# A change to a kernel

A Trainium2 kernel in raw Bass. Each change is traced through the code before it is run; then its result is given, and at the end why.

## The inputs

From the reference program:

~~~python
kernel_name = 'mk_decoder_preln_d1_seqx_r4_f1fa40'
~~~

The reference program's inputs, by name, type and shape:

~~~text
x: float32 [8, 256, 512]
ctx_2048: float32 [8, 256, 512]
mask_Bx1x2048_fk1: float32 [8, 1, 512]
L0_attn_W_qkv: float32 [8192, 512]
L0_attn_W_z: float32 [4096, 512]
L0_attn_W_b: float32 [32, 512]
L0_attn_W_a: float32 [32, 512]
L0_attn_conv_w: float32 [8192, 1, 4]
L0_attn_dt_bias: float32 [32]
L0_attn_A_log: float32 [32]
L0_attn_norm_w: float32 [128]
L0_attn_W_out: float32 [512, 4096]
L0_xattn_Wq: float32 [256, 256]
L0_xattn_bq: float32 [256]
L0_xattn_Wk: float32 [256, 256]
L0_xattn_bk: float32 [256]
L0_xattn_Wv: float32 [256, 256]
L0_xattn_bv: float32 [256]
L0_ffn_W1: float32 [2048, 512]
L0_ffn_W2: float32 [512, 2048]
L0_ffn_W3: float32 [2048, 512]
~~~

## The kernel

This version passes the check below. Parts that the changes do not touch are left out, as marked.

~~~python
from contextlib import ExitStack
import numpy as np
import concourse.bass as bass
from concourse import mybir
F32 = mybir.dt.float32
F32R = mybir.dt.float32r
F16 = mybir.dt.float16
ALU = mybir.AluOpType
ACT = mybir.ActivationFunctionType
AX_X = mybir.AxisListType.X
P = 128
BATCH, SEQ, HID = 8, 256, 512
# ... lines 13 to 15 left out
HK, PV, TAPS = 16, 2, 4
NV = HK * PV
CHUNKS = 2 + 2 * PV
WIN = 512
# ... lines 20 to 27 left out
class Section:
# ... lines 29 to 32 left out
    def is_first(self):
        return isinstance(self.head, int) and self.head * NSEC + self.k == 0
class Event:
    def __init__(self, sem, per_round):
        self.sem, self.n = sem, per_round
    def wait(self, eng, rnd, idx):
        if isinstance(rnd, Section):
            eng.wait_ge(self.sem, rnd.head * (NSEC * self.n) + (rnd.k * self.n + idx + 1))
        else:
            eng.wait_ge(self.sem, rnd * self.n + (idx + 1))
    def wait_before(self, eng, rnd):
        if isinstance(rnd, Section):
            if not rnd.is_first():
                self.wait(eng, rnd + -1, self.n - 1)
        elif not isinstance(rnd, int) or rnd > 0:
            eng.wait_ge(self.sem, rnd * self.n)
# ... lines 49 to 55 left out
    def sem(self, name):
        return self.nc.alloc_semaphore(name)
    def event(self, name, per_round=1):
        return Event(self.sem(name), per_round)
def layernorm_transposed(nc, tag, x_all, cols, xh, xl, load=None):
    with ExitStack() as ctx:
# ... lines 62 to 68 left out
        loaded = m.sem(tag + "loaded")
# ... lines 70 to 140 left out
def gates(nc, xh, xl, wab_d, gate_const, cols, beta, decay):
    with ExitStack() as ctx:
# ... lines 143 to 150 left out
        sp = m.sb("gate_sp", [P, TILES, NV])
# ... lines 152 to 155 left out
        loaded, split, product, taken, turned, copied, step, astep = (m.sem(n) for n in (
# ... lines 157 to 163 left out
        def _(pe):
            pe.wait_ge(split, 2)
            for w in range(NSEC):
# ... lines 167 to 169 left out
                for k in range(KT):
                    for a, b in ((wh, xh), (wl, xh), (wh, xl)):
                        mm = pe.matmul(wide[w % 2][0:2 * NV, :], a[:, k, :], b[:, k, w * WIN:(w + 1) * WIN],
# ... lines 173 to 175 left out
            for i in range(TILES):
                pe.wait_ge(taken, i * P // WIN + 1)
                pe.transpose(bank[i // 8][:, (i % 8) * 2 * NV:(i % 8 + 1) * 2 * NV], gt[:, i * P:(i + 1) * P],
                             cols["ident"][0:2 * NV, 0:2 * NV]).then_inc(turned, 1)
        @block.vector
        def _(dve):
            dve.wait_ge(loaded, 16)
# ... lines 183 to 195 left out
            dve.reciprocal(beta[:, :, :], eb[:, :, :]).then_inc(step, 1)
# ... lines 197 to 203 left out
        def _(act):
            act.preload_act_table_set(LOG_EXP)
            for w in range(NSEC):
                act.wait_ge(product, w + 1)
                act.activation(gt[:, w * WIN:(w + 1) * WIN], wide[w % 2][0:2 * NV, :], ACT.Copy).then_inc(taken, 1)
            for j in range(2):
                act.wait_ge(turned, 8 * (j + 1))
                act.activation(g[:, j * 8:(j + 1) * 8, :], bank[j][:, :].rearrange("p (i h) -> p i h", i=8),
                               ACT.Copy).then_inc(copied, 1)
            act.wait_ge(copied, 2)
            act.activation(eb[:, :, :], g[:, :, 0:NV], ACT.Exp, scale=-1.0).then_inc(astep, 1)
# ... lines 215 to 218 left out
            act.activation(sp[:, :, :], sp[:, :, :], ACT.Ln, bias=cols["one"]).then_inc(astep, 1)
def delta_net(nc, y_all, xh, xl, w_d, conv_w, cols, kmask, lmask, half_mask, mgt, beta, decay):
    with ExitStack() as ctx:
        m = Memory(nc, ctx)
        NM = 2 * PV
        WC = KT * P
        KEY, QUERY, VALUE, GATE = 0, 1, 2, 2 + PV
# ... lines 226 to 267 left out
        E = {}
# ... lines 269 to 280 left out
        ident, ident16, ones = cols["ident"], cols["ident16"], cols["ones"]
# ... lines 282 to 295 left out
        def pe_project(pe, t, bp, j, hk_w, s, half):
# ... lines 297 to 309 left out
            for k in (2 * half, 2 * half + 1):
                for a, b in ((w_hi, xh), (w_hi, xl), (w_lo, xh)):
                    mm = pe.matmul(pj[j % 2][:, :], a[:, j, k * P:(k + 1) * P],
                                   b[:, k, bp * WIN:(bp + 1) * WIN], start=(n == 0), stop=(n == 3 * KT - 1))
                    n += 1
            if half == 1:
                mm.then_inc(E["pj" if j < GATE else "pz"].sem, 1)
        def pe_norms(pe, t):
            E["ksq"].wait(pe, t, 0)
            pe.matmul(ms[0][:, :], ones, ksq[:, :], start=True, stop=True).then_inc(E["kssp"].sem, 1)
        def pe_kq(pe, t, i):
# ... lines 321 to 327 left out
            pe.matmul(bank[:, 0:SEQ], kn[:, o:o + P], right[:, o:o + SEQ], start=True, stop=False,
                      skip_group_check=True)
            pe.matmul(bank[:, SEQ:TRI], kn[:, o + P:o + SEQ], right[:, o + P:o + SEQ], start=False, stop=True,
                      skip_group_check=True).then_inc(E["kq"].sem, 1)
# ... lines 332 to 343 left out
        def pe_values(pe, s, c):
# ... lines 345 to 347 left out
            for q in range(NM):
                o = (q // PV) * SEQ + c * P
                mm = pe.transpose(pj[c][:, mat(q)], cv[VALUE + q % PV][:, o:o + P], ident)
            mm.then_inc(E["vt"].sem, 1)
        def pe_out_norms(pe, s, p, more):
# ... lines 353 to 355 left out
            pe.matmul(ms[p][:, :], ones, osq[p][:, :], start=True, stop=True).then_inc(E["oss"].sem, 1)
        def pe_y(pe, s, hk, i, bank_read):
# ... lines 358 to 366 left out
            for p in range(PV):
                for a, b in ((g_hi, wo_hi), (g_hi, wo_lo), (g_lo, wo_hi)):
                    mm = pe.matmul(pj[i % 2][:, :], a[p][:, i * P:(i + 1) * P], b[:, p, :], start=(n == 0),
                                   stop=(n == 3 * PV - 1))
                    n += 1
            mm.then_inc(E["y"].sem, 1)
        def pe_first(pe, s, c, after_out):
# ... lines 374 to 378 left out
            for q in range(NM):
                mm = pe.matmul(tu_bank[c][:, mat(q)], u_i[c][:, mat(q)], ident16, start=(q == 0),
                               stop=(q == NM - 1), skip_group_check=True)
            mm.then_inc(E["t0"].sem, 1)
        def pe_x(pe, s, lv, c, after_out):
# ... lines 384 to 386 left out
            for q in range(NM):
                mm = pe.matmul(xp[c][:, half(q)], a_n[:, c, mat(q)], runs(t_i[c][:, mat(q)], lv),
                               start=(q == 0), stop=(q == NM - 1), skip_group_check=True)
            mm.then_inc(E["xp"].sem, 1)
        def pe_tu(pe, s, lv, c):
            E["xm"].wait(pe, s, 2 * (lv - 1) + c)
            x = x_l[c][lv - 1]
            if lv < LEVELS - 1:
# ... lines 395 to 397 left out
                for q in range(NM):
                    mm = pe.matmul(tu_bank[c][:, half(NM + q)], x[:, mat(q)], runs(u_i[c][:, mat(q)], lv, 1),
                                   start=False, stop=(q == NM - 1), skip_group_check=True)
            else:
                for q in range(NM):
                    mm = pe.matmul(tu_bank[c][:, mat(q)], x[:, mat(q)], u_i[c][:, mat(q)], start=(q == 0),
                                   stop=(q == NM - 1), skip_group_check=True)
            mm.then_inc(E["tu"].sem, 1)
        def pe_group(pe, bank, left, right, event):
            for q in range(NM):
                mm = pe.matmul(bank[:, mat(q)], left(q), right[:, mat(q)], start=(q == 0), stop=(q == NM - 1),
                               skip_group_check=True)
            mm.then_inc(E[event].sem, 1)
        def pe_section(pe, s, bp, hk, prev, nxt):
# ... lines 412 to 474 left out
            for p in range(PV):
                for bl in range(2):
# ... lines 477 to 480 left out
                    mm = pe.matmul(xp[p][:, o + P:o + SEQ], delta[1][:, mat(q)],
                                   b_t[:, q, SEQ:TRI], start=False, stop=True, skip_group_check=True)
                mm.then_inc(E["op"].sem, 1)
# ... lines 484 to 486 left out
        def pe_prologue(pe):
            first = Section(0, 0)
# ... lines 489 to 492 left out
            E["kss"].wait(pe, first, 0)
# ... lines 494 to 502 left out
        def act_conv(act, t, j):
# ... lines 504 to 513 left out
            act.activation(cv[j][:, :], pj[j % 2][:, :], ACT.Copy,
                           scale=conv_t[:, j * TAPS + TAPS - 1:(j + 1) * TAPS])\
               .then_inc(E["c3"].sem, 1)
        def act_gate(act, s, p):
            E["pz"].wait(act, s, p)
            E["sz"].wait_before(act, s)
            act.activation(ez[p][:, :], pj[p][:, :], ACT.Exp, scale=-1.0).then_inc(E["ez"].sem, 1)
            E["g2"].wait_before(act, s)
            act.activation(sz[p][:, :], pj[p][:, :], ACT.Copy).then_inc(E["zc"].sem, 1)
        def act_sigmoid(act, s, p):
# ... lines 524 to 526 left out
            act.activation(ez[p][:, :], ez[p][:, :], ACT.Exp, scale=-1.0).then_inc(E["rz"].sem, 1)
# ... lines 528 to 532 left out
        def act_norms(act, t):
            E["kss"].wait(act, t, 0)
            act.activation(krn[:, :], krn[:, :], ACT.Ln, scale=SS_SCALE).then_inc(E["kln"].sem, 1)
# ... lines 536 to 538 left out
        def act_out_norms(act, s, p):
# ... lines 540 to 543 left out
            act.activation(gat[p][:, :], gat[p][:, :], ACT.Exp, scale=-0.5).then_inc(E["ors"].sem, 1)
# ... lines 545 to 548 left out
        def act_round_gated(act, s, p):
            E["g2"].wait(act, s, p)
            act.activation(g_hi[p][:, :], gat[p][:, :], ACT.Copy).then_inc(E["ghi"].sem, 1)
        def act_section(act, s, bp, hk, prev, nxt):
# ... lines 553 to 557 left out
            for c in range(2):
                E["vt"].wait(act, s, c)
                act.activation(v_t[:, c, :], pj[c][:, :], ACT.Copy).then_inc(E["vc"].sem, 1)
# ... lines 561 to 563 left out
            for c in range(2):
# ... lines 565 to 567 left out
                act.activation(t_i[c], tu_bank[c][:, :], ACT.Copy).then_inc(E["tc"].sem, 1)
            if nxt:
                act_conv(act, s + 1, KEY)
            for lv in range(1, LEVELS):
                for c in range(2):
# ... lines 573 to 577 left out
                    else:
                        act.activation(u_f[:, c, :], tu_bank[c][:, :], ACT.Copy).then_inc(E["uc"].sem, 1)
# ... lines 580 to 584 left out
                if lv == 4:
                    E["vc"].wait(act, s, 0)
                    act.activation(v_r[:, :], v_t[:, 0, :], ACT.Copy).then_inc(E["vr"].sem, 1)
# ... lines 588 to 590 left out
            act.activation(d0[:, :], xp[0][:, :], ACT.Copy).then_inc(E["d0"].sem, 1)
# ... lines 592 to 598 left out
            act.activation(d0[:, :], xp[0][:, :], ACT.Copy).then_inc(E["d0"].sem, 1)
            act_sigmoid(act, s, 1)
        def act_prologue(act):
            first = Section(0, 0)
# ... lines 603 to 689 left out
        def dve_gated(dve, s):
            for p in range(PV):
                E["ors"].wait(dve, s, p)
                dve.scalar_tensor_tensor(out=gat[p][:, :], in0=xp[p][:, :], scalar=cols["norm_w"], in1=gat[p][:, :],
# ... lines 694 to 717 left out
        def dve_section(dve, s, bp, hk, prev, nxt):
# ... lines 719 to 726 left out
            for lv in range(1, LEVELS):
                if lv in (5, 6) and prev:
                    dve_y(dve, s + -1, prev[1], 2 * lv - 9)
                for c in range(2):
# ... lines 731 to 733 left out
                    keep = half_mask[:, lv - 1, :].rearrange("p (n i) -> p n i", i=1 << lv).unsqueeze(1)
                    dve.tensor_tensor(out, of, keep.to_broadcast([P, NM, P >> (lv + 1), 1 << lv]), ALU.mult)\
# ... lines 736 to 739 left out
                elif lv in (1, 3, 5):
# ... lines 741 to 745 left out
                elif fill:
# ... lines 747 to 785 left out
        def dve_prologue(dve):
            first = Section(0, 0)
            dve.wait_ge(pads, 3)
            dve.wait_ge(ones_set, 2 * (LEVELS - 1))
            dve_conv_weights(dve, first, 0)
            dve_decay_columns(dve, first, 0, 0)
            for j in range(GATE):
                dve_conv(dve, first, j)
            dve_decays(dve, first, 0)
            dve_decays(dve, first, 1)
            dve_norm_guard(dve, first)
            dve_normed(dve, first)
            for i in range(4):
                dve_masked(dve, first, i)
            dve_decays(dve, first, 2)
            dve_decays(dve, first, 3)
# ... lines 802 to 807 left out
        def run(eng, prologue, section, epilogue):
            def head(hk, first, last):
                for bp in range(NSEC):
                    prev = (hk, bp - 1) if bp else None if first else (hk - 1, NSEC - 1)
# ... lines 812 to 819 left out
        def load_weights(sp, hk, first):
            for j in range(PIECES):
                if j >= RING:
                    w_split.wait(sp, hk, 2 * (j - RING) + 1)
                elif not first:
# ... lines 825 to 831 left out
        def split_weights(pool, hk, first):
            for j in range(PIECES):
# ... lines 834 to 836 left out
                if not first and j < CHUNKS:
                    E["pj" if j < GATE else "pz"].wait(pool, hk * NSEC - 1, j % 4)
                elif not first:
# ... lines 840 to 845 left out
        def _(pool):
# ... lines 847 to 850 left out
            for x in x_l[0] + x_l[1]:
                pool.tensor_copy(by_mat(x[:, :]), ident16.unsqueeze(1).to_broadcast([P, NM, P])).then_inc(ones_set, 1)
# ... lines 853 to 864 left out
def row_stats(nc, tag, x_all, cols, mv, rstd):
    with ExitStack() as ctx:
# ... lines 867 to 881 left out
        def _(act):
            act.preload_act_table_set(LOG_EXP)
            act.wait_ge(mv_done, TILES)
            act.activation(lnv[:, :], mv[:, :, 1], ACT.Ln, bias=cols["ln_eps"]).then_inc(lnv_done, 1)
            act.wait_ge(lnv_done, 1)
            act.activation(rstd[:, :], lnv[:, :], ACT.Exp, scale=-0.5).then_inc(rstd_done, 1)
            act.wait_ge(rstd_done, 1)
XS, XH, XD = 256, 16, 16
HH = XH // 2
# ... lines 891 to 899 stand in the diff
        mv = m.sb("x_mv", [P, TILES, 2])
        rstd = m.sb("x_rstd", [P, TILES])
        row_stats(nc, "x_", x_all, cols, mv, rstd)
        wq, wk, wv = (m.sb(n, [P, 2, XS]) for n in ("wq", "wk", "wv"))
        bqk = m.sb("bqk", [P, 2, 2])
        bv = m.sb("bv", [P, XS])
        sel = m.sb("sel", [4, 2])
# ... lines 907 to 919 left out
        vsb = m.sb("v_sb", [P, 4, P])
        qs = [m.sb(f"q_stack{i}", [K_ROWS, HH, HID], F32R) for i in range(2)]
        ks = [m.sb(f"k_stack{i}", [K_ROWS, HH, HID], F32R) for i in range(2)]
        vz = [m.sb(f"v_placed{i}", [P, 4, HH, 2 * XD]) for i in range(2)]
        half = m.sb("x_half", [P, 2])
        RP = 8
        pt = m.sb("probs", [P, RP, HID])
        mx = [m.sb(f"row_max{i}", [P, 8]) for i in range(2)]
        mxh = m.sb("neg_max_hi", [8, P], F32R)
        mxl = m.sb("neg_max_lo", [8, P], F32R)
        nb = [m.sb(f"av_out{e}", [P, HID]) for e in range(2)]
        nm = m.sb("numerators", [P, HID])
        rd = m.sb("attended", [P, HID])
# ... lines 933 to 939 stand in the diff
        pb, turn = m.ps("prep"), m.ps("turn")
        E = {n: m.event("x_" + n, k) for n, k in dict(
            tn=2, src=32, mb=16, mr4=16, mbq=1, mval=2, mhi=2, mhs=2, mst=2,
# ... lines 943 to 949 stand in the diff
        def batches(eng, start, unit):
            start(eng)
            for f in range(2):
                unit(eng, f, 0, f, True, True)
            with eng.Fori(1, BATCH - 1) as b:
                for f in range(2):
                    unit(eng, b * 2 + f, b, f, True, True)
            for f in range(2):
                unit(eng, (BATCH - 1) * 2 + f, BATCH - 1, f, f == 0, False)
        @block.sync
        def _(sp):
            for dst, key in ((wq[:, :, :], "x_wq"), (wk[:, :, :], "x_wk"), (wv[:, :, :], "x_wv"),
# ... lines 962 to 967 stand in the diff
            def load(b, first):
                if not first:
                    E["pv"].wait(sp, b * 2 - 1, 0)
                    E["full"].wait(sp, b * 2 - 1, 1)
                sp.dma_start(src[:, :, :], a["ctx"][b]).then_inc(E["src"].sem, 32)
                sp.dma_start(mbp[:, :], a["mask"][b].to_broadcast([P, HID])).then_inc(E["mb"].sem, 16)
                sp.dma_start(mr4[:, :], a["mask"][b].to_broadcast([4, HID])).then_inc(E["mr4"].sem, 16)
            def parts(u, f, side):
                E["hi"].wait(sp, u, side)
# ... lines 977 to 991 stand in the diff
                                     parts_d[f, side, part].rearrange("(j e d) t -> e d j t", e=2, d=XD)[e])\
                            .then_inc(done.sem, 16)
            def stack_masks(b, f, e):
                done = E["st0"] if e == 0 else E["st1"]
                E["mst"].wait(sp, b, 1)
                for side, dst in ((0, qs[f]), (1, ks[f])):
# ... lines 998 to 1063 stand in the diff
            if not is_first(u) and not is_first(u - 1):
                E["vsb"].wait(pe, u - 1, 0)
            E["tn"].wait(pe, b, 1)
            for k in range(2):
                mm = pe.matmul(pb[:, :], wq[:, k, f * P:(f + 1) * P], tn[:, k, :], start=(k == 0), stop=(k == 1))
            mm.then_inc(E["pq"].sem, 1)
        def pe_keys(pe, u, b, f):
            E["full"].wait(pe, u, 0)
            E["src"].wait(pe, b, 31)
            for k in range(2):
                mm = pe.matmul(pb[:, :], wk[:, k, f * P:(f + 1) * P], src[:, k, :], start=(k == 0), stop=(k == 1))
            mm.then_inc(E["pk"].sem, 1)
        def pe_source_values(pe, f, keys_before):
            E["full"].wait(pe, keys_before, 1)
            if not isinstance(keys_before, int) or keys_before >= 3:
                E["o"].wait(pe, keys_before - 3, 0)
            for st in range(4):
                for k in range(2):
                    mm = pe.matmul(pb[:, st * P:(st + 1) * P], src[:, k, st * P:(st + 1) * P],
                                   wv[:, k, f * P:(f + 1) * P], start=(st == 0 and k == 0),
                                   stop=(st == 3 and k == 1), skip_group_check=True)
            mm.then_inc(E["pv"].sem, 1)
        def pe_pass1(pe, u, f, n):
            if n == 0:
                E["st0"].wait(pe, u, 16 * 10 - 1)
            elif n == 16:
                E["st1"].wait(pe, u, 16 * 10 - 1)
            if n >= 2:
                E["rm"].wait(pe, u, n - 2)
            else:
                E["rm"].wait_before(pe, u)
            h, tt = 2 * (n % 16 // 4) + n // 16, n % 4
            pe.matmul(s1[n % 2][:, :], qs[f][0:R_MAX, h, tt * P:(tt + 1) * P], ks[f][0:R_MAX, h, :],
                      start=True, stop=True).then_inc(E["s1"].sem, 1)
        def pe_turn_max(pe, u, g):
            E["rm"].wait(pe, u, 8 * g + 7)
            if g:
# ... lines 1101 to 1106 stand in the diff
                E["mr"].wait(pe, u, 2 * n + 31)
            if n >= 2:
                E["ex"].wait(pe, u, n - 2)
            else:
                E["ex"].wait_before(pe, u)
            h, st = 2 * (n % 4) + n // 16, n % 16 // 4
            pe.matmul(s2[n % 2][:, :], ks[f][:, h, st * P:(st + 1) * P], qs[f][:, h, :],
                      start=True, stop=True).then_inc(E["s2"].sem, 1)
        def pe_values(pe, u, f, k):
            e, st = k // 4, k % 4
            if k == 0:
                E["vz"].wait(pe, u, 1)
            if st == 0 and not is_first(u):
                E["oc"].wait(pe, u - 1, e)
            E["ex"].wait(pe, u, 4 * k + 3)
            for j in range(QD):
# ... lines 1123 to 1149 stand in the diff
            pe.wait_ge(zeroed, 2)
            pe_queries(pe, 0, 0, 0)
            pe_keys(pe, 0, 0, 0)
            pe_source_values(pe, 0, 0)
            E["vsb"].wait(pe, 0, 0)
            pe_queries(pe, 1, 0, 1)
            pe_keys(pe, 1, 0, 1)
            for n in range(LEAD):
# ... lines 1158 to 1160 left out
        def pe_unit(pe, u, b, f, has1, has2):
            for n in range(STEPS):
                pe_scores(pe, u, f, n)
                ahead = n + LEAD
                if ahead < STEPS:
                    pe_pass1(pe, u, f, ahead)
                elif has1:
                    pe_pass1(pe, u + 1, 1 - f, ahead - STEPS)
                k = n // 4 - 1
                if n % 4 == 1 and k >= 0:
                    pe_values(pe, u, f, k)
                elif n % 4 == 1 and not is_first(u):
                    pe_values(pe, u - 1, 1 - f, SETS - 1)
                if n == 1 and has1:
                    pe_source_values(pe, 1 - f, u + 1)
                if n == 9 and has2:
# ... lines 1177 to 1194 stand in the diff
        def act_part(act, u, i):
            E["full"].wait(act, u, i)
            E["sw"].wait_before(act, u)
            act.activation(qk_hi[i][:, :], qk_full[i][:, :], ACT.Copy).then_inc(E["hi"].sem, 1)
        def act_max(act, u, g):
            E["mt"].wait(act, u, g)
            if g == 0:
                E["mw"].wait_before(act, u)
# ... lines 1203 to 1208 stand in the diff
            E["mix"].wait_before(act, u)
            act.activation(nb[e][:, :], av[e][:, :], ACT.Copy).then_inc(E["oc"].sem, 1)
        def act_start(act):
            for u in range(2):
                for i in range(2):
# ... lines 1214 to 1219 stand in the diff
                    act_out(act, u - 1, 1)
                if n == 20:
                    act_out(act, u, 0)
                E["s2"].wait(act, u, n)
                if n >= 8 and n % 4 == 0:
                    E["av"].wait(act, u, n // 4 - 2)
                elif n in (0, 4) and not is_first(u):
                    E["av"].wait(act, u - 1, SETS - 2 + n // 4)
# ... lines 1228 to 1242 stand in the diff
            if not first:
                E["pq"].wait(dve, b * 2 - 1, 0)
                E["full"].wait(dve, b * 2 - 1, 0)
            for c in range(2):
                i = b * 2 + c
                dve.tensor_scalar(tn[:, c, :], x_all[:, bass.ds(i, 1), :].rearrange("p a b -> p (a b)"),
                                  mv[:, bass.ds(i, 1), 0], rstd[:, bass.ds(i, 1)], ALU.subtract, ALU.mult)\
# ... lines 1250 to 1252 left out
        def dve_masked(dve, u, b, f, i):
# ... lines 1254 to 1257 left out
            dve.scalar_tensor_tensor(out=qk_full[i][:, :], in0=pb[:, :], scalar=bqk[:, i, f:f + 1],
                                     in1=(mbq, mbp)[i][:, :], op0=ALU.add, op1=ALU.mult).then_inc(E["full"].sem, 1)
        def dve_source_values(dve, u, f):
            E["pv"].wait(dve, u, 0)
            E["vz"].wait_before(dve, u)
            dve.tensor_tensor(vsb[:, :, :], pb[:, :].rearrange("p (s d) -> p s d", s=4),
                              bv[:, f * P:(f + 1) * P].unsqueeze(1).to_broadcast([P, 4, P]), ALU.add)\
               .then_inc(E["vsb"].sem, 1)
        def dve_maximum(dve, u, n):
            g, i = n // 8, n % 8
            E["s1"].wait(dve, u, n)
            if i == 0 and g >= 2:
                E["mt"].wait(dve, u, g - 2)
            elif i == 0 and not is_first(u):
                E["mt"].wait(dve, u - 1, g + 2)
            dve.reduce_max(mx[g % 2][:, i:i + 1], s1[n % 2][:, :], AX_X).then_inc(E["rm"].sem, 1)
        def dve_max_rest(dve, u, g):
            E["mxh"].wait(dve, u, g)
            dve.scalar_tensor_tensor(out=mxl[:, :], in0=turn[0:8, 0:P], scalar=-1.0, in1=mxh[:, :].bitcast(F32),
                                     op0=ALU.mult, op1=ALU.subtract).then_inc(E["mxl"].sem, 1)
# ... lines 1278 to 1284 stand in the diff
            dve.tensor_tensor(rd[:, :], nm[:, :], pb[:, :], ALU.mult).then_inc(E["o"].sem, 1)
        def dve_start(dve):
            dve_target(dve, 0, True)
            for i in range(2):
                dve_masked(dve, 0, 0, 0, i)
            dve_source_values(dve, 0, 0)
            for i in range(2):
# ... lines 1292 to 1298 stand in the diff
                ahead = n + LEAD
                if ahead < STEPS:
# ... lines 1301 to 1319 stand in the diff
            if not has1:
                dve_recip(dve, u)
                dve_out(dve, u)
        @block.vector
        def _(dve):
            dve.wait_ge(loaded, 16 * 8)
            batches(dve, dve_start, dve_unit)
        def pool_mask(pool, b, first):
            E["mr4"].wait(pool, b, 15)
            if not first:
# ... lines 1330 to 1344 left out
        def pool_rest(pool, u, i):
            E["hi"].wait(pool, u, i)
            E["sw"].wait_before(pool, u)
            pool.tensor_tensor(qk_lo[i][:, :], qk_full[i][:, :], qk_hi[i][:, :].bitcast(F32), ALU.subtract)\
                .then_inc(E["lo"].sem, 1)
        def pool_values(pool, u, b, f, before):
            E["vsb"].wait(pool, u, 0)
            if before is not None:
                E["av"].wait(pool, before, SETS - 1)
            placed = vz[f][:, :, :, :].rearrange("p s (j e) c -> p s j e c", e=2)
            values = vsb[:, :, :].rearrange("p s (j e d) -> p s j e d", e=2, d=XD)
            for e in range(2):
                pool.tensor_tensor(placed[:, :, :, e, XD * e:XD * (e + 1)], values[:, :, :, e, :],
                                   mcol[:, b, :].unsqueeze(2).unsqueeze(3).to_broadcast([P, 4, QD, XD]), ALU.mult)\
                    .then_inc(E["vz"].sem, 1)
        def pool_mix(pool, u):
            E["oc"].wait(pool, u, 1)
            E["o"].wait_before(pool, u)
            pool.tensor_scalar(nm[:, :], nb[0][:, :], half[:, 0:1], None, ALU.mult).then_inc(E["mix"].sem, 1)
            E["x"].wait_before(pool, u)
            pool.tensor_scalar(rd[:, :], nb[1][:, :], half[:, 1:2], None, ALU.mult).then_inc(E["mix"].sem, 1)
            E["mix"].wait(pool, u, 1)
            pool.tensor_tensor(nm[:, :], nm[:, :], rd[:, :], ALU.add).then_inc(E["mix"].sem, 1)
        def pool_recip(pool, u):
            E["rc"].wait(pool, u, 0)
            E["rx"].wait_before(pool, u)
            pool.tensor_tensor(rt[:, :, :, :], rc[:, :, :].unsqueeze(3).to_broadcast([P, 4, HH, XD]),
                               mcol[:, u // 2, :].unsqueeze(2).unsqueeze(3).to_broadcast([P, 4, HH, XD]), ALU.mult)                .then_inc(E["rt"].sem, 1)
        def pool_final(pool, u):
            E["o"].wait(pool, u, 0)
# ... lines 1375 to 1380 stand in the diff
            pool.wait_ge(zeroed, 2)
            for i in range(2):
                pool_rest(pool, 0, i)
            pool_mask(pool, 0, True)
            pool_values(pool, 0, 0, 0, None)
            for i in range(2):
                pool_rest(pool, 1, i)
            for u in range(UNITS):
                if u < UNITS - 1:
                    pool_values(pool, u + 1, (u + 1) // 2, (u + 1) % 2, u - 1 if u else None)
# ... lines 1391 to 1402 stand in the diff
            pool_final(pool, UNITS - 1)
FH = 2048
FC = FH // P
FG = 4
def hadamard_weights(nc, a, wd_hi, wd_lo):
    with ExitStack() as ctx:
        m = Memory(nc, ctx)
# ... lines 1410 to 1412 left out
        loaded = [m.sem(f"had_loaded{i}") for i in range(4)]
# ... lines 1414 to 1419 left out
        def _(sp):
            sp.dma_start(had[:, :], a["consts"][:, 2 * P:3 * P]).then_inc(loaded[0], 16)
            for i in range(4):
                sp.dma_start(buf[0][:, 4 * i:4 * i + 4, :], a["f_w2"][:, 4 * i:4 * i + 4, :]).then_inc(loaded[i], 16)
        @block.tensor
        def _(pe):
            for c in range(FC):
                if c % 4 == 0:
                    pe.wait_ge(loaded[c // 4], 16 if c else 32)
# ... lines 1429 to 1432 left out
        def _(act):
            for c in range(FC):
                act.wait_ge(product, c + 1)
                act.activation(buf[1][:, c, :], bank[c % 2][:, :], ACT.Copy, scale=float(np.float32(1 / np.sqrt(FH))))\
                   .then_inc(copied, 1)
            for c in range(FC):
# ... lines 1439 to 1442 left out
                act.activation(wd_hi[:, c, :], buf[1][:, c, :], ACT.Copy).then_inc(hi_done, 1)
# ... lines 1444 to 1466 left out
def feed_forward(nc, x_all, xh, xl, wd_hi, wd_lo, a):
    with ExitStack() as ctx:
# ... lines 1469 to 1479 left out
        E = {n: m.event("f_" + n, k) for n, k in dict(gp=FG, lp=FG, sg=FG, hid=FG, hhi=FG, hlo=FG, down=FG,
                                                      out=4).items()}
# ... lines 1482 to 1486 left out
        def _(sp):
            def load(g, first):
                for j in range(2 * FG):
                    if j >= 2:
                        w_split.wait(sp, g, 2 * (j - 2) + 1)
                    elif not first:
                        w_split.wait(sp, g - 1, 2 * (j + 2 * FG - 2) + 1)
                    sp.dma_start(raw[:, j % 2, :], a["f_w13"][g * (2 * FG) + j]).then_inc(w_loaded[j % 2].sem, 16)
            load(0, True)
            with sp.Fori(1, GROUPS) as g:
                load(g, False)
        @block.gpsimd
        def _(pool):
            def split(g, first):
                for j in range(2 * FG):
                    w_loaded[j % 2].wait(pool, g, 16 * (j // 2) + 15)
                    if not first:
# ... lines 1504 to 1511 left out
        def pe_up(pe, g, r, w, c):
# ... lines 1513 to 1518 left out
            for j, bank in ((0, gp), (1, lp)):
                n = 0
                for k in range(KT):
                    for p, q in ((w_hi, xh), (w_hi, xl), (w_lo, xh)):
                        mm = pe.matmul(bank[c % 2][:, :], p[:, c, j, k * P:(k + 1) * P],
                                       q[:, k, w * WIN:(w + 1) * WIN], start=(n == 0), stop=(n == 3 * KT - 1))
                        n += 1
                mm.then_inc(E["gp" if j == 0 else "lp"].sem, 1)
        def pe_down(pe, g, r, c):
# ... lines 1528 to 1530 left out
            for t in range(4):
                n = 0
                for p, q in ((h_hi, wd_hi), (h_hi, wd_lo), (h_lo, wd_hi)):
                    mm = pe.matmul(acc[t][:, :], p[c % 2][:, t * P:(t + 1) * P],
# ... lines 1535 to 1537 left out
            mm.then_inc(E["down"].sem, 1)
        @block.tensor
        def _(pe):
            def group(g, last):
                for w in range(NW):
                    r = g * NW + w
                    for c in range(FG):
                        if c < FG - 1:
                            pe_up(pe, g, r, w, c + 1)
                        elif w < NW - 1:
                            pe_up(pe, g, r + 1, w + 1, 0)
                        elif not last:
# ... lines 1550 to 1557 left out
        def _(act):
            def slices(r):
                for c in range(FG):
# ... lines 1561 to 1571 left out
                    act.activation(h_hi[c % 2][:, :], hid[:, :], ACT.Copy).then_inc(E["hhi"].sem, 1)
# ... lines 1573 to 1599 left out
def build(nc, a):
    with ExitStack() as ctx:
# ... lines 1602 to 1605 left out
        ones = m.sb("ones", [P, P])
        cols = dict(ident=consts[:, 0:P], ones=ones[:, :], ln_eps=small[:, 0:1], rms_eps=small[:, 1:2], one=small[:, 2:3],
                    half_ln_scale=small[:, 3:4], norm_w=small[:, 4:5])
        out_v = a["out"].rearrange("b (c p) d -> p (b c) d", p=P)
        with ExitStack() as attn:
# ... lines 1611 to 1623 left out
            with ExitStack() as c0:
                m0 = Memory(nc, c0)
                lmask32 = m0.sb("lmask32", [P, LEVELS, P])
                loaded, made = m0.sem("const_loaded"), m0.sem("const_made")
                block = c0.enter_context(nc.Block())
                @block.sync
                def _(sp):
                    sp.dma_start(mgt[:, :], a["consts"][:, P:2 * P]).then_inc(loaded, 16)
                    sp.dma_start(consts[:, :], a["consts"][:, 0:P]).then_inc(loaded, 16)
                    sp.dma_start(lmask32[:, :, :], a["lmask"]).then_inc(loaded, 16)
                    sp.dma_start(kmask[:, :, :], a["kmask"]).then_inc(loaded, 16)
                    sp.dma_start(conv_w[:, :], a["conv_w"]).then_inc(loaded, 16)
                    sp.dma_start(gate_const[:, :, :], a["gate_const"]).then_inc(loaded, 16)
                    sp.dma_start(small[:, 4:5], a["norm_w"]).then_inc(loaded, 16)
                    xv = a["x"].rearrange("b (c p) d -> p (b c) d", p=P)
                    for i in range(4):
                        sp.dma_start(y_all[:, 4 * i:4 * i + 4, :], xv[:, 4 * i:4 * i + 4, :]).then_inc(loaded, 16)
                    sp.wait_ge(loaded, 176)
                @block.vector
                def _(dve):
# ... lines 1644 to 1647 left out
                    dve.memset(ones[:, :], 1.0).then_inc(made, 1)
                    dve.wait_ge(loaded, 176)
# ... lines 1650 to 1681 left out
def host_layout(i):
    f = np.float32
    r = np.arange(P)
    ident = (r[:, None] == r[None, :]).astype(f)
    mgt = (r[:, None] > r[None, :]).astype(f)
    had = np.array([[(-1.0) ** bin(x & y).count("1") for y in range(P)] for x in range(P)], f)
    strict, upper, full = (r[:, None] < r[None, :]), (r[:, None] <= r[None, :]), np.ones((P, P), bool)
# ... lines 1689 to 1694 left out
    parts = [wq[nk:2 * nk].reshape(HK, 1, P, HID), wq[:nk].reshape(HK, 1, P, HID),
# ... lines 1696 to 1736 left out
~~~

## The check

Each version is built for the chip and then run in the instruction-level simulator with its race detector on. The run must end, and the outputs must be finite and agree with the reference within bounds. A version can fail by a data race, a semaphore race, a deadlock, NaN or inf, wrong values, a read of memory that it has not written, or a refusal by the build. The simulator fills memory that was never written with NaN and refuses most reads of bytes that still belong to an earlier tile.

## Change 1, to the kernel above

~~~diff
--- before.py
+++ after.py
@@ -891,9 +891,9 @@
 QD = HH // 2
 UNITS = 2 * BATCH
 NEG = 1e6
-LEAD = 26
+LEAD = 28
 STEPS, SETS = 4 * HH, HH
-R_MASK, R_MAX, K_ROWS = 4 * XD, 4 * XD + 4, 4 * XD + 6
+R_MASK, R_MAX, K_ROWS = 4 * XD, P - 2, P
 def cross_attention(nc, x_all, cols, a):
     with ExitStack() as ctx:
         m = Memory(nc, ctx)
@@ -933,7 +933,7 @@
         rc = m.sb("recip_den", [P, 4, HH])
         rt = m.sb("recip_masked", [P, 4, HH, XD])
         parts_d = nc.dram_tensor("qk_parts", [2, 2, 2, P, HID], F32).ap()
-        max_d = nc.dram_tensor("row_maxima", [2, 8, P], F32).ap()
+        max_d = nc.dram_tensor("row_maxima", [2, 2, 8, P], F32).ap()
         s2 = [m.ps(f"s2_{i}") for i in range(2)]
         s1 = [m.ps(f"s1_{i}") for i in range(2)]
         av = [m.ps(f"av{e}") for e in range(2)]
@@ -943,7 +943,7 @@
             pq=1, pk=1, pv=1, full=2, hi=2, lo=2, vsb=1, vz=2, st0=16 * 10, st1=16 * 10,
             s1=STEPS, rm=STEPS, mt=4, mxh=4, mxl=4, mr=64, mw=128, sw=64, s2=STEPS, ex=STEPS,
             av=SETS, oc=2, dt=1, rc=1, rt=1, rx=1, mix=3, o=1, x=1).items()}
-        loaded, zeroed, ones_in = m.sem("x_loaded"), m.sem("x_zeroed"), m.sem("x_ones_in")
+        loaded, zeroed, ones_in, blank, blank_odd = (m.sem("x_" + n) for n in ("loaded", "zeroed", "ones_in", "blank", "blank_odd"))
         block = ctx.enter_context(nc.Block())
         def is_first(u):
             return isinstance(u, int) and u == 0
@@ -962,6 +962,8 @@
                              (bqk[:, :, :], "x_bqk"), (bv[:, :], "x_bv"), (sel[:, :], "x_sel"),
                              (mcol[:, :, :], "mask_col"), (half[:, :], "x_half")):
                 sp.dma_start(dst, a[key]).then_inc(loaded, 16)
+            sp.wait_ge(blank, 2)
+            sp.wait_ge(blank_odd, 2)
             for f in range(2):
                 sp.dma_start(ks[f][R_MAX:R_MAX + 2, :, :].bitcast(F32).rearrange("r h (q t) -> r (h q) t", t=P),
                              cols["ones"][0:2, :].unsqueeze(1).to_broadcast([2, HH * 4, P])).then_inc(ones_in, 16)
@@ -977,15 +979,14 @@
                 sp.dma_start(parts_d[f, side, 0], qk_hi[side][:, :].bitcast(F32)).then_inc(E["sw"].sem, 16)
                 E["lo"].wait(sp, u, side)
                 sp.dma_start(parts_d[f, side, 1], qk_lo[side][:, :].bitcast(F32)).then_inc(E["sw"].sem, 16)
-            def stack(u, f, e, before, rows):
-                if rows[0] == 0:
-                    if before is not None:
-                        E["s2"].wait(sp, before, 16 * e + 15)
-                    elif u:
-                        E["s1"].wait(sp, 0, 16 * e)
-                    E["sw"].wait(sp, u, 63)
+            def stack(u, f, e, before):
+                if before is not None:
+                    E["s2"].wait(sp, before, 16 * e + 15)
+                elif u:
+                    E["s1"].wait(sp, 0, 16 * e)
+                E["sw"].wait(sp, u, 63)
                 done = E["st0"] if e == 0 else E["st1"]
-                for r in rows:
+                for r in range(4):
                     for side, dst in ((0, qs[f]), (1, ks[f])):
                         part = (r >> 1) if side == 0 else (r & 1)
                         sp.dma_start(dst[r * XD:(r + 1) * XD, e:HH:2, :].bitcast(F32),
@@ -998,66 +999,30 @@
                     sp.dma_start(dst[R_MASK:R_MASK + 4, e:HH:2, :].bitcast(F32),
                                  mst[:, side, :].bitcast(F32).unsqueeze(1).to_broadcast([4, QD, HID]))\
                         .then_inc(done.sem, 16)
-            def max_out(u, g):
-                E["mxl"].wait(sp, u, g)
-                if g == 0:
-                    E["mr"].wait_before(sp, u)
-                else:
-                    E["mr"].wait(sp, u, 16 * g - 1)
-                for i, part in enumerate((mxh, mxl)):
-                    sp.dma_start(max_d[i], part[:, :].bitcast(F32)).then_inc(E["mw"].sem, 16)
-            def max_in(u, f, g):
-                E["mw"].wait(sp, u, 32 * g + 31)
-                h0 = 4 * (g % 2) + g // 2
-                sp.dma_start(qs[f][R_MAX:R_MAX + 2, h0:h0 + 3:2, :].bitcast(F32),
-                             max_d.rearrange("o (h q) t -> o h (q t)", h=2)).then_inc(E["mr"].sem, 16)
-            def unit(sp, u, b, f, has1, has2):
-                first = is_first(u)
-                nb1 = b if f == 0 else b + 1
-                if has1:
-                    stack(u + 1, 1 - f, 1, None if first else u - 1, (0, 1))
-                max_out(u, 2)
-                if has1:
-                    stack(u + 1, 1 - f, 1, None, (2, 3))
-                max_in(u, f, 2)
-                if has1:
-                    stack_masks(nb1, 1 - f, 1)
-                if has2 and f == 0:
-                    load(b + 1, False)
-                max_out(u, 3)
-                max_in(u, f, 3)
-                if has2:
-                    parts(u + 2, f, 0)
-                    parts(u + 2, f, 1)
-                    stack(u + 2, f, 0, u, (0, 1))
-                if has1:
-                    max_out(u + 1, 0)
-                if has2:
-                    stack(u + 2, f, 0, None, (2, 3))
-                if has1:
-                    max_in(u + 1, 1 - f, 0)
-                if has2:
-                    stack_masks(b + 1, f, 0)
-                if has1:
-                    max_out(u + 1, 1)
-                    max_in(u + 1, 1 - f, 1)
-            def start(sp):
+            def start():
                 load(0, True)
                 for side in range(2):
                     parts(0, 0, side)
                 for e in range(2):
-                    stack(0, 0, e, None, (0, 1, 2, 3))
+                    stack(0, 0, e, None)
                     stack_masks(0, 0, e)
                 for side in range(2):
                     parts(1, 1, side)
-                stack(1, 1, 0, None, (0, 1, 2, 3))
+                stack(1, 1, 0, None)
                 stack_masks(0, 1, 0)
-                for g in range(2):
-                    max_out(0, g)
-                    max_in(0, 0, g)
-            start(sp)
+            start()
             for u in range(UNITS):
-                unit(sp, u, u // 2, u % 2, u < UNITS - 1, u < UNITS - 2)
+                b, f = u // 2, u % 2
+                if u < UNITS - 1:
+                    stack(u + 1, 1 - f, 1, u - 1 if u else None)
+                    stack_masks((u + 1) // 2, 1 - f, 1)
+                if u < UNITS - 2:
+                    if f == 0:
+                        load(b + 1, False)
+                    parts(u + 2, f, 0)
+                    parts(u + 2, f, 1)
+                    stack(u + 2, f, 0, u)
+                    stack_masks(b + 1, f, 0)
         def pe_queries(pe, u, b, f):
             if not is_first(u):
                 E["full"].wait(pe, u - 1, 1)
@@ -1101,6 +1066,8 @@
                 E["mxl"].wait(pe, u, g - 1)
             else:
                 E["mxl"].wait_before(pe, u)
+                if not isinstance(u, int) or u > 1:
+                    E["rc"].wait(pe, u - 2, 0)
             pe.transpose(turn[0:8, 0:P], mx[g % 2][:, :], cols["ident"]).then_inc(E["mt"].sem, 1)
         def pe_scores(pe, u, f, n):
             if n % 16 == 0:
@@ -1123,27 +1090,23 @@
                 mm = pe.matmul(av[e][32 * j:32 * j + 32, :], vz[f][:, st, 2 * j + e, :], pt[:, (4 * k + j) % RP, :],
                                start=(st == 0), stop=(st == 3))
             mm.then_inc(E["av"].sem, 1)
-        def pe_denominators(pe, u, has1, has2):
-            E["oc"].wait(pe, u, 1)
-            if has2:
-                E["full"].wait(pe, u + 3, 1)
-            elif has1:
-                E["vsb"].wait(pe, u + 2, 0)
-            if not has1:
-                E["o"].wait(pe, u - 1, 0)
-            for t in range(4):
-                for e in range(2):
-                    c = 16 * (1 - e)
-                    mm = pe.matmul(pb[:, t * HH + e:(t + 1) * HH:2], nb[e][:, t * P:(t + 1) * P],
-                                   cols["ident"][:, c:P:32], start=(t == 0 and e == 0), stop=(t == 3 and e == 1),
-                                   skip_group_check=True)
-            mm.then_inc(E["dt"].sem, 1)
-        def pe_spread(pe, u):
-            E["rt"].wait(pe, u, 0)
-            for t in range(4):
-                mm = pe.matmul(pb[:, t * P:(t + 1) * P], rt[:, t, :, :].rearrange("p h d -> p (h d)"),
-                               cols["ident"], start=(t == 0), stop=(t == 3), skip_group_check=True)
-            mm.then_inc(E["rx"].sem, 1)
+        def pe_denominators(pe, u, t):
+            if t == 0:
+                E["oc"].wait(pe, u, 1)
+            for e in range(2):
+                c = 16 * (1 - e)
+                mm = pe.matmul(turn[:, 2 * P + t * HH + e:2 * P + (t + 1) * HH:2], nb[e][:, t * P:(t + 1) * P],
+                               cols["ident"][:, c:P:32], start=(t == 0 and e == 0), stop=(t == 3 and e == 1),
+                               skip_group_check=True)
+            if t == 3:
+                mm.then_inc(E["dt"].sem, 1)
+        def pe_spread(pe, u, t):
+            if t == 0:
+                E["rt"].wait(pe, u, 0)
+            mm = pe.matmul(pb[:, t * P:(t + 1) * P], rt[:, t, :, :].rearrange("p h d -> p (h d)"), cols["ident"],
+                           start=(t == 0), stop=(t == 3), skip_group_check=True)
+            if t == 3:
+                mm.then_inc(E["rx"].sem, 1)
         def pe_start(pe):
             pe.wait_ge(loaded, 16 * 8)
             pe.wait_ge(ones_in, 32)
@@ -1177,18 +1140,27 @@
                     pe_queries(pe, u + 2, b + 1, f)
                 if n == 12 and has2:
                     pe_keys(pe, u + 2, b + 1, f)
-                if n == 15 and not is_first(u):
-                    pe_denominators(pe, u - 1, has1, has2)
-                if n == 18 and not is_first(u):
-                    pe_spread(pe, u - 1)
-                if n == 7:
+                if 8 <= n < 12 and not is_first(u):
+                    if n == 8:
+                        E["mxl"].wait(pe, u, 3)
+                    pe_denominators(pe, u - 1, n - 8)
+                if 18 <= n < 22 and not is_first(u):
+                    if n == 18 and has2:
+                        E["full"].wait(pe, u + 2, 1)
+                    elif n == 18 and has1:
+                        E["vsb"].wait(pe, u + 1, 0)
+                    pe_spread(pe, u - 1, n - 18)
+                if n == 5:
                     pe_turn_max(pe, u, 3)
-                elif n in (15, 23, 31) and has1:
+                elif n in (13, 21, 29) and has1:
                     pe_turn_max(pe, u + 1, n // 8 - 1)
             if not has1:
                 pe_values(pe, u, f, SETS - 1)
-                pe_denominators(pe, u, False, False)
-                pe_spread(pe, u)
+                for t in range(4):
+                    pe_denominators(pe, u, t)
+                E["o"].wait(pe, u - 1, 0)
+                for t in range(4):
+                    pe_spread(pe, u, t)
         @block.tensor
         def _(pe):
             batches(pe, pe_start, pe_unit)
@@ -1203,6 +1175,20 @@
             else:
                 E["mw"].wait(act, u, 32 * g - 1)
             act.activation(mxh[:, :], turn[0:8, 0:P], ACT.Copy, scale=-1.0).then_inc(E["mxh"].sem, 1)
+        def act_max_out(act, u, g):
+            E["mxh"].wait(act, u, g)
+            E["mxl"].wait(act, u, g)
+            if g >= 2:
+                E["mr"].wait(act, u, 16 * g - 17)
+            elif not is_first(u):
+                E["mr"].wait(act, u - 1, 16 * g + 47)
+            for i, part in enumerate((mxh, mxl)):
+                act.dma_start(max_d[g % 2, i], part[:, :].bitcast(F32)).then_inc(E["mw"].sem, 16)
+        def act_max_in(act, u, f, g):
+            E["mw"].wait(act, u, 32 * g + 31)
+            h0 = 4 * (g % 2) + g // 2
+            act.dma_start(qs[f][R_MAX:R_MAX + 2, h0:h0 + 3:2, :].bitcast(F32),
+                          max_d[g % 2].rearrange("o (h q) t -> o h (q t)", h=2)).then_inc(E["mr"].sem, 16)
         def act_out(act, u, e):
             E["av"].wait(act, u, 4 * e + 3)
             E["dt"].wait_before(act, u)
@@ -1214,6 +1200,9 @@
                     act_part(act, u, i)
             for g in range(3):
                 act_max(act, 0, g)
+                act_max_out(act, 0, g)
+                if g < 2:
+                    act_max_in(act, 0, 0, g)
         def act_unit(act, u, b, f, has1, has2):
             for n in range(STEPS):
                 if n == 4 and not is_first(u):
@@ -1228,15 +1217,29 @@
                 act.activation(pt[:, n % RP, :], s2[n % 2][:, :], ACT.Exp).then_inc(E["ex"].sem, 1)
                 if n in (11, 14) and has2:
                     act_part(act, u + 2, n // 14)
-                if n == 7:
+                if n == 4:
+                    act_max_in(act, u, f, 2)
+                elif n == 5:
                     act_max(act, u, 3)
+                elif n == 7:
+                    act_max_out(act, u, 3)
+                elif n == 12:
+                    act_max_in(act, u, f, 3)
+                elif n in (13, 21, 29) and has1:
+                    act_max(act, u + 1, n // 8 - 1)
                 elif n in (15, 23, 31) and has1:
-                    act_max(act, u + 1, n // 8 - 1)
+                    act_max_out(act, u + 1, n // 8 - 1)
+                elif n in (20, 28) and has1:
+                    act_max_in(act, u + 1, 1 - f, n // 8 - 2)
             if not has1:
                 act_out(act, u, 1)
         @block.scalar
         def _(act):
             act.preload_act_table_set(LOG_EXP)
+            for t in (qs[1], ks[1]):
+                act.activation(t[R_MASK:, :, :].rearrange("p h (q t) -> p (h q) t", t=P),
+                               cols["ones"][R_MASK:, :].unsqueeze(1).to_broadcast([P - R_MASK, HH * 4, P]), ACT.Copy,
+                               scale=0.0).then_inc(blank_odd, 1)
             act.wait_ge(loaded, 16 * 8)
             batches(act, act_start, act_unit)
         def dve_target(dve, b, first):
@@ -1278,7 +1281,7 @@
         def dve_recip(dve, u):
             E["dt"].wait(dve, u, 0)
             E["rt"].wait_before(dve, u)
-            dve.reciprocal(rc[:, :, :], pb[:, 0:4 * HH].rearrange("p (t h) -> p t h", h=HH)).then_inc(E["rc"].sem, 1)
+            dve.reciprocal(rc[:, :, :], turn[:, 2 * P:2 * P + 4 * HH].rearrange("p (t h) -> p t h", h=HH)).then_inc(E["rc"].sem, 1)
         def dve_out(dve, u):
             E["rx"].wait(dve, u, 0)
             E["mix"].wait(dve, u, 2)
@@ -1292,7 +1295,7 @@
                 dve_masked(dve, 1, 0, 1, i)
             for n in range(LEAD):
                 dve_maximum(dve, 0, n)
-                if n in (10, 18):
+                if n in (10, 18, 26):
                     dve_max_rest(dve, 0, n // 8 - 1)
         def dve_unit(dve, u, b, f, has1, has2):
             for n in range(STEPS):
@@ -1301,19 +1304,17 @@
                     dve_maximum(dve, u, ahead)
                 elif has1:
                     dve_maximum(dve, u + 1, ahead - STEPS)
-                if n == 1:
-                    dve_max_rest(dve, u, 2)
-                elif n == 8:
+                if n == 6:
                     dve_max_rest(dve, u, 3)
-                elif n in (16, 24) and has1:
-                    dve_max_rest(dve, u + 1, n // 8 - 2)
+                elif n in (14, 22, 30) and has1:
+                    dve_max_rest(dve, u + 1, n // 8 - 1)
                 if n == 2 and has1:
                     dve_source_values(dve, u + 1, 1 - f)
                 if n == 4 and has2 and f == 0:
                     dve_target(dve, b + 1, False)
-                if n == 16 and not is_first(u):
+                if n == 12 and not is_first(u):
                     dve_recip(dve, u - 1)
-                if n == 20 and not is_first(u):
+                if n == 24 and not is_first(u):
                     dve_out(dve, u - 1)
                 if n in (10, 13) and has2:
                     dve_masked(dve, u + 2, b + 1, f, n // 13)
@@ -1375,6 +1376,9 @@
             pool.tensor_tensor(x_all[:, u, :], x_all[:, u, :], rd[:, :], ALU.add).then_inc(E["x"].sem, 1)
         @block.gpsimd
         def _(pool):
+            for t in (qs[0], ks[0]):
+                pool.memset(t[R_MASK:, :, :].bitcast(F32), 0.0).then_inc(blank, 1)
+            pool.wait_ge(blank, 2)
             for f in range(2):
                 pool.memset(vz[f][:, :, :, :], 1.0).then_inc(zeroed, 1)
             pool.wait_ge(loaded, 16 * 8)
@@ -1391,12 +1395,14 @@
                 if u:
                     pool_mix(pool, u - 1)
                 if u < UNITS - 2:
-                    for i in range(2):
-                        pool_rest(pool, u + 2, i)
+                    pool_rest(pool, u + 2, 0)
+                if u:
+                    pool_recip(pool, u - 1)
+                if u < UNITS - 2:
+                    pool_rest(pool, u + 2, 1)
                     if u % 2 == 0:
                         pool_mask(pool, u // 2 + 1, False)
                 if u:
-                    pool_recip(pool, u - 1)
                     pool_final(pool, u - 1)
             pool_mix(pool, UNITS - 1)
             pool_recip(pool, UNITS - 1)
~~~

### Trace

1. The diff, hunk by hunk.
 - `LEAD` 26→28, `R_MAX` 68→126, `K_ROWS` 70→128. Maxima and ones rows move to partitions 126..127; pass 1 contracts 126 rows.
 - `max_d` becomes `[2, 2, 8, P]`, two slots chosen by `g % 2`.
 - New semaphores `blank`, `blank_odd`; SP waits for both before the ones DMAs.
 - SP: `stack` loses `rows`; `max_out`/`max_in` leave SP and the unit loop is rewritten.
 - PE: denominators go to bank `turn` columns 256.., split by `t`; spread split by `t`; `turn_max` gains an `rc` wait; its trips become 5, 13, 21, 29.
 - ACT: new `act_max_out`, `act_max_in` DMAs on `mw`, `mr`; zeroing of `qs[1]`, `ks[1]`.
 - DVE: reciprocal reads `turn`; trips for `dve_max_rest`, recip and out move.
 - Pool: memset of `qs[0]`, `ks[0]`; `pool_recip` moved between the two rests.

2. Who writes rows 68..125 before pass 1 reads `qs[f][0:R_MAX, ...]`? R_MASK is 64. Pool's memset covers 64..127 of the even pair; ACT's copy with `scale=0.0` covers the odd pair. The source `cols["ones"][64:]` is set in `build`; its shape [64, 32, 128] equals the output, since 8 heads × 4 = 32. SP waits `blank` 2 and `blank_odd` 2, then issues the ones DMAs, and PE waits `ones_in` 32. Masks and stacks are later SP DMAs. Rows 126..127 of `ks` hold ones and those of `qs` hold the maxima, excluded from pass 1. Closed by `sp.wait_ge(blank_odd, 2)` and its pair.

3. Stack counts: 4 r × 2 sides × 16 = 128, plus 2 mask DMAs at 16 = 32, giving 160 = the per-round `st0`/`st1`. `mw` gets 4 × 2 × 16 = 128 per unit, `mr` 4 × 16 = 64. The constants agree.

4. Bank `turn`: PE denominators of u-1 at n = 8..11 share it with the max transposes. At n = 8 PE waits `E["mxl"].wait(pe, u, 3)`, so DVE's last read of the transposes is over; ACT's read precedes it through `mxh`. The next transpose, at n = 13, waits `rc` of round (u+1)-2 = u-1, incremented by DVE at n = 12. `start=True` at t = 0 clears only written bits over the bank, and the old transposes are already consumed. Units 0 and 1 skip the `rc` wait correctly. Closed.

5. Can the new ordering deadlock? Middle unit: `rm` 31 appears at DVE n = 3. PE turns group 3 at n = 5, ACT copies at n = 5, DVE subtracts at n = 6, ACT sends at n = 7 and loads at n = 12; PE scores need `mr` 64 only at n = 16. Denominators need `oc` from ACT n = 4; DVE n = 12 recip needs `dt` from PE n = 11. Pool's recip precedes its wait for the second `hi` at ACT n = 14, and PE's spread at n = 18 needs that `rt`. No cycle appears. The startup trips of PE's transposes are left out, but ACT already consumed three groups at start before the change.

6. `pb` reuse: spread at n = 18 waits `full` of u+2, index 1, which DVE reaches at n = 13; in the penultimate unit it waits `vsb`. DVE reads at n = 24, and the next source-value matmul waits `o`. Closed.

7. `mxh`/`mxl` as DMA sources: `act_max` for g waits `mw` 32g, so both sends of g-1 are complete before `mxh` is rewritten, and DVE rewrites `mxl` only after `mxh`. Each `mw` wait covers everything issued so far. Closed.

8. The `mr` waits. Before, `max_out` waited `16 * g - 1`, meaning the count of all g earlier loads of the unit, so only one load could be in flight. Now the lines are `if g >= 2: E["mr"].wait(act, u, 16 * g - 17)` and `elif not is_first(u): E["mr"].wait(act, u - 1, 16 * g + 47)`. Question: can a later `max_in` be in flight at that wait?

9. Startup by hand, u = 0. ACT issues max_out(0); waits `mw` 32; issues max_in(0), +16 on `mr`. Group 1: `act_max` waits `mt` and `mw` 32. `act_max_out(0, 1)` has g < 2 and `is_first`, so no `mr` wait. After `mw` 64, max_in(1) is issued, +16 on the same `mr`. Group 2: `act_max_out(0, 2)` waits `mr` ≥ 16·2-17+1 = 16. Both loads may be outstanding on `mr`, with a possible total of 32.

10. Does anything order max_in(0)'s completion before max_in(1)'s issue? The `mw` 64 wait counts the stores and not the load's increments on `mr`; `mt`, `mxh`, `mxl` come from PE, ACT and DVE work on group 1, none of which waits on `mr`. PE's wait on `mr` 32 sits in `pe_scores`, after the start. No wait on `mr` comes between them. Being issued from one ACT queue does not by itself order their counts: the Trainium skill's DMA page says completion is not FIFO per issuing engine, and that with two DMAs in flight on one semaphore a wait can pass before the earlier one has landed, so each in-flight slot needs its own semaphore.

11. The count of 16 can therefore mix increments of both loads. max_out(2) then writes `max_d[0]`, which max_in(0) reads. The wait is there for this slot reuse.

12. Middle trips repeat it. In unit u, max_in(2) is issued at n = 4 and max_in(3) at n = 12; max_out(3) at n = 7 waits only 32 counts. At n = 15 max_out(u+1, 0) waits the count 48 of unit u with 48 and 64 both outstanding. At n = 31 max_out(u+1, 2) waits 16 of round u+1 after max_in(u+1, 1) was issued at n = 28. PE's waits at 32 and 64 are at full counts for those issued before them. A wait such as 48 is below the issued total of two unordered loads, so it is ambiguous.

13. Elsewhere the printed code avoids partial waits: `loaded[i]` per quarter, `w_loaded[j % 2]` per ring slot, `st0` and `st1` apart. The new `mr` waits are the ones found below an outstanding total.

14. Ranking: the ambiguous `mr` ≥ 16 wait at startup comes first and is structural. Values might come out right in a kindly timed run, and a detector that assumed queue order would let it by, but two unordered loads feeding one threshold below their total is a semaphore race. The forecast is a failure by a semaphore race on `mr`.

Verdict before the run: it fails with a semaphore race (chance of passing: 22 in 100).

### Result

The version failed with a semaphore race.

~~~text
SemaphoreRace: Activation (I-12292) waits for semaphore $202 x_mr >= 16, which can be met by Activation (I-12276) (incremented it to 16) and also by Activation (I-12285) (incremented it to 32): on hardware the wait may pass after either.
~~~

## Trying a fix

Steps 9 to 12 found it: `x_mr >= 16` is Activation's wait in `act_max_out(0, 2)`; I-12276 and I-12285 are `max_in(0)` and `max_in(1)`, unordered. The repair here orders successive loads; one wait in `act_max_in` covers every trip, units included, without another semaphore.

~~~diff
--- before.py
+++ after.py
@@ -1187,4 +1187,8 @@
         def act_max_in(act, u, f, g):
             E["mw"].wait(act, u, 32 * g + 31)
+            if g == 0:
+                E["mr"].wait_before(act, u)
+            else:
+                E["mr"].wait(act, u, 16 * g - 1)
             h0 = 4 * (g % 2) + g // 2
             act.dma_start(qs[f][R_MAX:R_MAX + 2, h0:h0 + 3:2, :].bitcast(F32),
~~~

Each load is now issued after the full count of its predecessor, so the thresholds 16 and 48 can no longer mix two loads, and the later increments are ordered after the counted ones. The two slots of `max_d` stay. The new waits concern only loads that Activation issued earlier, so no deadlock cycle arises. The main risk is a second fault, in the new PE, DVE or Pool trips, hidden by this one. Chance of passing: 77 in 100.

The patched version passed the check.

The run confirms that the reported race is gone and that no other fault stops the check; the patched version was not run on a chip. The patch cures the fault but adds more order than needed: it keeps both slots of `max_d` and waits on `mr` before each load, which makes the `mr` waits in `act_max_out` redundant. A semaphore per slot, chosen by `g % 2`, would be another place to mend.

## Why change 1 failed

By the message and the Trainium skill's DMA page, a wait below the total in flight does not tell whose increments it counted. An uncounted increment is safe when it is ordered after the wait or after the counted increments. Before the change, SP's `max_out` waited for all earlier loads, so only one was in flight.

On a chip early increments can meet such a threshold. By that page each load's slowest dimension is 2, giving k = 2 as written, so 14 increments post at once per load. Were both loads still in flight, their 28 would already exceed the threshold (not run).

The trace in hindsight. Steps 9 and 10 decided it.

Step 12 is false where it counts "max_out(3) at n = 7 waits only 32 counts" among trips that repeat the fault. PE's `pe_scores` at n = 0 already waits for 32 and ACT's `s2` wait at n = 0 follows it, so 32 is met before `max_in(2)` is issued at n = 4. The waits for 48 at n = 15 and for 16 of the next round at n = 31 do repeat the fault.

Step 14's doubt about a detector that trusts queue order is settled: this one does not for these two increments. Step 5 leaned on startup transposes that are left out; the patched version keeps those lines and passed.

To carry over. When loads that were issued one at a time are allowed to overlap, recheck each wait on their shared semaphore: a threshold below the total in flight is made sound by a semaphore per buffer slot or by each later load ordered after the wait or after the full counts, on that semaphore, of the loads that the wait counts.
